# A change to a kernel

A Trainium2 kernel in raw Bass. Each change is traced through the code before it is run; then its result is given, and at the end why.

## The inputs

From the reference program:

~~~python
kernel_name = 'mk_flamingo_gated_d4_seqx_r4_6bbbd5'
~~~

The reference program's inputs, by name, type and shape:

~~~text
x: float32 [8, 256, 256]
ctx_1024: float32 [8, 77, 256]
mask_BxSxS2_bf1: bool [8, 256, 77]
g_xattn: float32 [4]
g_ffn: float32 [4]
L0_xattn_Wq: float32 [256, 256]
L0_xattn_bq: float32 [256]
L0_xattn_Wk: float32 [256, 256]
L0_xattn_bk: float32 [256]
L0_xattn_Wv: float32 [256, 256]
L0_xattn_bv: float32 [256]
L0_xattn_Wo: float32 [256, 256]
L0_xattn_bo: float32 [256]
L0_ffn_router_w: float32 [256, 8]
L0_ffn_router_b: float32 [8]
L0_ffn_sw1: float32 [256, 512]
L0_ffn_sb1: float32 [512]
L0_ffn_sw2: float32 [512, 256]
L0_ffn_sb2: float32 [256]
L0_ffn_rw1: float32 [8, 256, 512]
L0_ffn_rb1: float32 [8, 512]
L0_ffn_rw2: float32 [8, 512, 256]
L0_ffn_rb2: float32 [8, 256]
L1_xattn_Wq: float32 [256, 1024]
L1_xattn_Wkv: float32 [256, 2048]
L1_xattn_Wo: float32 [1024, 256]
L1_xattn_null_kv: float32 [2, 64]
L1_xattn_q_scale: float32 [64]
L1_xattn_k_scale: float32 [64]
L1_xattn_ln_in_g: float32 [256]
L1_xattn_ln_in_b: float32 [256]
L1_xattn_ln_ctx_g: float32 [256]
L1_xattn_ln_ctx_b: float32 [256]
L1_xattn_ln_out_g: float32 [256]
L1_xattn_ln_out_b: float32 [256]
L1_ffn_Wr: float32 [256, 8]
L1_ffn_br: float32 [8]
L1_ffn_W1: float32 [8, 256, 1024]
L1_ffn_b1: float32 [8, 1024]
L1_ffn_W2: float32 [8, 1024, 256]
L1_ffn_b2: float32 [8, 256]
L2_xattn_Wq: float32 [256, 1024]
L2_xattn_bq: float32 [1024]
L2_xattn_Wk: float32 [256, 1024]
L2_xattn_bk: float32 [1024]
L2_xattn_Wv: float32 [256, 1024]
L2_xattn_bv: float32 [1024]
L2_xattn_Wo: float32 [1024, 256]
L2_xattn_bo: float32 [256]
L2_ffn_gate_W: float32 [8, 256]
L2_ffn_gate_b: float32 [8]
L2_ffn_wi_W: float32 [1024, 256]
L2_ffn_wi_b: float32 [1024]
L2_ffn_wo_W: float32 [256, 1024]
L2_ffn_wo_b: float32 [256]
L2_ffn_lora_A: float32 [8, 4, 256]
L2_ffn_lora_B: float32 [8, 1024, 4]
L3_xattn_Wq: float32 [256, 256]
L3_xattn_bq: float32 [256]
L3_xattn_Wk: float32 [256, 256]
L3_xattn_bk: float32 [256]
L3_xattn_Wv: float32 [256, 256]
L3_xattn_bv: float32 [256]
L3_xattn_Wo: float32 [256, 256]
L3_xattn_bo: float32 [256]
L3_ffn_gate_w: float32 [8, 256]
L3_ffn_gate_bias: float32 [8]
L3_ffn_w1: float32 [8, 256, 256]
L3_ffn_w3: float32 [8, 256, 256]
L3_ffn_w2: float32 [8, 256, 256]
L3_ffn_sw1: float32 [512, 256]
L3_ffn_sw3: float32 [512, 256]
L3_ffn_sw2: float32 [256, 512]
~~~

## The kernel

This version passes the check below. Parts that the changes do not touch are left out, as marked.

~~~python
from contextlib import ExitStack
import concourse.bass as bass
import numpy as np
from concourse import mybir
F32 = mybir.dt.float32
F32R = mybir.dt.float32r
U8 = mybir.dt.uint8
I32 = mybir.dt.int32
ACT = mybir.ActivationFunctionType
ALU = mybir.AluOpType
AX = mybir.AxisListType
P = 128
NBATCH = 8
SEQ = 256
D = 256
DC = D // P
TOKENS = NBATCH * SEQ
TILES = TOKENS // P
TPB = SEQ // P
# ... lines 20 to 28 left out
BLOCK = 256
BLOCKS = (2 * TOKENS + 8 * (BLOCK - 1)) // BLOCK
# ... lines 31 to 57 left out
class Step:
    def __init__(self, engine, sem, per=0, base=0):
        self.engine, self.t = engine, Tally(sem, per, base)
    def round(self, i):
        self.t.round(i)
    def did(self, ins):
        self.t.add(ins)
    def then(self, ins):
        self.t.add(ins)
        self.engine.wait_ge(self.t.sem, self.t.value())
# ... lines 68 to 71 left out
def build(nc, dram, out, stages):
    with ExitStack() as whole:
# ... lines 74 to 81 left out
        def resident(name, shape, dt=F32):
            return whole.enter_context(nc.sbuf_tensor(name, shape, dt))
        psum = whole.enter_context(nc.psum_tensor("psum", [P, 8, BANK], F32))
# ... lines 85 to 93 left out
        stats = resident("stats", [P, TILES, 6])
        mv = resident("mv", [P, TILES, 2])
        var = resident("var", [P, TILES])
# ... lines 97 to 103 stand in the diff
        homes.update(rows_room(nc, stages))
# ... lines 105 to 114 stand in the diff
        attentions, expert_layers = stages[0::2], stages[1::2]
        assert all(kind == "a" for kind, n in attentions) and all(kind == "f" for kind, n in expert_layers)
        for (_, a), (_, f), following in zip(attentions, expert_layers, [n for kind, n in attentions[1:]] + [None]):
# ... lines 118 to 133 left out
def own_follows(n):
    return n + 1 < len(ATTN) and ATTN[n + 1]["l2norm"]
def shared_room(nc, stages):
    homes = {}
    for kind, n in stages:
# ... lines 139 to 160 left out
        for rows in takes:
# ... lines 162 to 165 left out
def rows_room(nc, stages):
    homes = {}
    for kind, n in stages:
        cfg = (ATTN if kind == "a" else FFN)[n]
        with ExitStack() as room:
            homes[cfg["name"], "xT"] = room.enter_context(nc.sbuf_tensor(f"{cfg['name']}_xT_home", [P, DC, TOKENS], F32))
    return homes
def query_weights(env, n):
    inner, w = HEADS * ATTN[n]["hd"], env["context_w"]
    names = ["wq"] + (["wqr"] if ATTN[n]["rope"] else [])
    first = 3 if ATTN[n]["hd"] == 16 else 1
    return {k: w[:, (first + j) * DC * inner:(first + j + 1) * DC * inner].rearrange("p (c i) -> p c i", c=DC)
            for j, k in enumerate(names)}
def rows_part(env, n, sb, xn, depth, bank, stated):
# ... lines 180 to 182 left out
    name, own = cfg["name"], cfg["l2norm"]
    xT = env["homes"][name, "xT"]
    banks, places = depth
    sems = {k: env["sem"](f"{name}r_{k}") for k in (
        "loaded", "chain", "var_done", "rstd_done", "once", "stats2", "x_normed", "x_turned", "x_out")}
# ... lines 188 to 195 left out
        step = Step(dve, sems["chain"], base=k)
# ... lines 197 to 201 left out
    def power(pool, k, tiles):
# ... lines 203 to 246 left out
    def turned_out(act, b):
# ... lines 248 to 271 left out
def context_part(env, n, sb, work, weights_loaded, rows):
    cfg = ATTN[n]
    nc, dram, psum, ident = env["nc"], env["dram"], env["psum"], env["ident"]
# ... lines 275 to 278 left out
    own, rope = cfg["l2norm"], cfg["rope"]
# ... lines 280 to 285 left out
    if own:
# ... lines 287 to 300 left out
        source = ctxnT
    else:
# ... lines 303 to 305 left out
        source = env["ctxT"]
# ... lines 307 to 320 left out
    sems = {k: env["sem"](f"{name}c_{k}") for k in (
        "early_in", "loaded", "null_in", "weights_in", "late_in", "chain", "cleared", "k_ready", "k_out", "v_ready", "v_out",
        "shaped", "bias_scaled", "cstats", "cvar_done", "crstd_done", "ctxn_done", "ctx_turned", "ctx_out", "squares",
        "squared", "inverted", "k_normed", "kn_turned", "kn_out")}
# ... lines 325 to 546 left out
    def values_out(dve, j):
# ... lines 548 to 553 left out
        if hd == 16:
            for odd in range(2):
                pairs = lambda v: v.rearrange("p (h o d) -> p h o d", o=2, d=hd)[:, :, odd, :]
# ... lines 557 to 565 left out
        step = Step(dve, sems["chain"])
# ... lines 567 to 573 left out
        step = Step(dve, sems["chain"])
# ... lines 575 to 588 left out
        step = Step(dve, sems["chain"])
# ... lines 590 to 622 left out
    return dict(own=own, load_early=load_early, load=load, load_late=load_late, normalise_start=normalise_start,
# ... lines 624 to 627 left out
                between=hd == 64 and not own, value_parts=len(v_list), rows=rows)
def emit_statistics(nc, dve, source, into, stats_done, var_done, rows=P, tiles=TILES, ready=False):
# ... lines 630 to 640 left out
def front_part(env, pair, n):
# ... lines 642 to 649 left out
    def sb(nm, shape, dt=F32):
        return pair.enter_context(nc.sbuf_tensor(f"{name}_{nm}", shape, dt))
# ... lines 652 to 661 left out
    else:
# ... lines 663 to 665 left out
        HC = UNIT // P
# ... lines 667 to 675 left out
    row = env["context_w"][:, spare_words:spare_words + D] if NB not in (0, E) else None
    if row is not None:
        loads += [(row[:], dram[f"{name}_b2"][NB - 1].partition_broadcast(P))]
    if routed and cfg["shared"]:
        HC = UNIT // P // (2 if cfg["act"] == "silu" else 1)
# ... lines 681 to 688 left out
    sems = {k: env["sem"](f"{name}f_{k}") for k in (
        "loaded", "stored", "chain", "var_done", "rstd_done", "normed", "row_gated", "row_added", "turned", "staged",
        "routed", "logits_out")}
    step = {}
# ... lines 693 to 701 left out
                sems["stored"], 16)
        sp.wait_ge(sems["loaded"], 16 * len(loads))
        if routed:
            sp.wait_ge(sems["stored"], 16 * NBATCH)
    def variance(dve, b):
        chain = step.setdefault("chain", Step(dve, sems["chain"]))
# ... lines 708 to 714 left out
    def power(pool, b):
# ... lines 716 to 743 left out
    def turned_out(act, b, bank):
# ... lines 745 to 770 left out
    f.update(load=load, store=store, variance=variance, power=power, normalise=normalise, turn=turn,
             turned_out=turned_out, route=route, logits_out=logits_out, turned_left=sems["staged"],
             logits_left=sems["logits_out"], gate_row=gate_row if row is not None else None, add_row=add_row)
    return f
def ffn_layer(env, scope, n, following, front):
    cfg = FFN[n]
    nc = env["nc"]
    def sb(name, shape, dt=F32):
        return scope.enter_context(nc.sbuf_tensor(f"{cfg['name']}_{name}", shape, dt))
    routed = cfg.get("routed", False)
    t = dict(front=front, last=following is None)
# ... lines 782 to 788 stand in the diff
        t["xh"], t["xl"] = (env["homes"][cfg["name"], k] for k in ("xh", "xl"))
        t["u3"] = sb("u3", [96, TOKENS], F32R)
    t["work"] = {"ctxnT": sb("spare", [P, DC * NBATCH * CTX])} if following is not None and own_follows(n) else {}
# ... lines 792 to 796 left out
        rows = rows_part(env, following, tables, *t["rows_places"](ATTN[following]), t["stated"])
    ahead = t["ahead"] = None if following is None else context_part(env, following, tables, t["work"], False, rows)
    with nc.Block() as block:
        @block.sync
        def _(sp):
            r_sync(sp)
# ... lines 803 to 810 stand in the diff
            e_gpsimd(pool)
            if ahead:
                t["operands_left"](pool)
# ... lines 814 to 834 left out
class Choice:
    def __init__(self, env, n, sb, sems, logits):
        nc, E = env["nc"], FFN[n]["experts"]
        self.nc, self.sems, self.logits, self.rank = nc, sems, logits, env["rank"]
# ... lines 839 to 846 left out
            self.sems["shifted"], 1)
    def exponentials(self, act):
        act.wait_ge(self.sems["shifted"], 1)
        self.nc.scalar.activation(self.b[:], self.a[:], ACT.Exp).then_inc(self.sems["exped"], 1)
# ... lines 851 to 853 left out
        dve.wait_ge(self.sems["exped"], 1)
# ... lines 855 to 867 left out
def find_rows(env, scope, n, t):
    cfg = FFN[n]
    nc, dram, psum, tg = env["nc"], env["dram"], env["psum"], env["tg"]
    before, ones, counting, marks, codes = (env[k] for k in ("before", "ones", "counting", "marks", "codes"))
    name, E = cfg["name"], cfg["experts"]
    gate = tg[:, 4 + n:5 + n]
    gates, logits, rb = t["gates"], t["front"]["logits"], t["front"]["rb"]
# ... lines 875 to 881 stand in the diff
    m2 = choose.m2
    thresholds, up_to = sb("thresholds", [P, E, 8]), sb("up_to", [P, E, E])
# ... lines 884 to 888 left out
    expert_f, rows_f = sb("expert_f", [P, BLOCKS]), sb("rows_f", [P, 2, TILES])
    consts = [(thresholds[:], dram["thresholds"]), (up_to[:], dram["up_to"]), (block_index[:], dram["block_index"])]
    low_row = sb("low_row", [P, 2 * TILES])
    reached, sums = sb("reached", [P, 2 * TILES]), sb("sums", [P, MARKS])
    source, wrapped = sb("source", [P, 2 * BLOCKS]), sb("wrapped", [P, 2 * BLOCKS])
# ... lines 894 to 900 stand in the diff
    def choose_two(dve, step):
# ... lines 902 to 911 left out
        nc.vector.tensor_tensor(oh1[:], oh1[:], oh2[:], ALU.add).then_inc(sems["chosen"], 1)
        dve.wait_ge(sems["chosen"], 1)
# ... lines 914 to 916 left out
            dve.wait_ge(sems["exped"], 1)
# ... lines 918 to 925 left out
    def place_rows(dve, step):
        pairs, wide = [P, TILES, E], [P, E, E]
        dve.wait_ge(sems["counted"], 1)
# ... lines 929 to 936 left out
        dve.wait_ge(sems["consts"], 16 * len(consts))
# ... lines 938 to 948 left out
        first = totals
        step.then(nc.vector.tensor_tensor(first[:], oh1[:], oh2[:], ALU.subtract))
# ... lines 951 to 957 stand in the diff
        nc.vector.tensor_scalar(t["block_expert"][:], expert_f[:], float(E - 1), None, ALU.min).then_inc(
            sems["blocks_done"], 1)
        t["beside"](dve, "rows")
        return first, have
    def invert_rows(dve, step):
        wide = [P, 2 * TILES, MARKS]
        rows = rows_f[:].rearrange("p k t -> p (k t)")
# ... lines 965 to 969 left out
            sems["coded"], 1)
        t["beside"](dve, "reached")
        dve.wait_ge(sems["chain"], step.t.value())
        for q in range(4):
# ... lines 974 to 976 left out
            nc.vector.tensor_tensor(same_row[:, some, :], low_row[:, some].unsqueeze(2).to_broadcast([P, 8, P]),
                                    counting[:, 0:P].unsqueeze(1).to_broadcast([P, 8, P]), ALU.is_equal).then_inc(
                                        sems["same"], 1)
        t["beside"](dve, "same")
    def decode_rows(dve, step):
# ... lines 982 to 990 stand in the diff
        first, spare = place_rows(dve, step)
# ... lines 992 to 999 left out
        pe.wait_ge(sems["chosen"], 1)
# ... lines 1001 to 1003 left out
                         stop=True).then_inc(sems["counted"], 1)
    def sum_codes(pe):
        pe.wait_ge(sems["coded"], 1)
        for j in range(2 * TILES):
            if j % 8 == 0:
                pe.wait_ge(sems["same"], j // 8 + 1)
            last = nc.tensor.matmul(psum[:, 7, 0:MARKS], same_row[:, j, :], at_least[:, j, :], start=(j == 0),
                                    stop=(j == 2 * TILES - 1))
        last.then_inc(sems["summed"], 1)
    t.update(count_chosen=count_chosen, sum_codes=sum_codes)
    return sync, vector
def choose_low_rank(env, scope, n, t):
# ... lines 1016 to 1018 left out
    def sb(nm, shape, dt=F32):
        return scope.enter_context(nc.sbuf_tensor(f"{name}_{nm}_sb", shape, dt))
    sems = {k: env["sem"](f"{name}_{k}") for k in ("chain", "shifted", "exped", "masked")}
    choose = Choice(env, n, sb, sems, t["front"]["logits"])
    um = t["um"] = sb("um", [P, TILES, 96])
    t.update(exponentials=choose.exponentials, masked=sems["masked"])
# ... lines 1025 to 1027 left out
        step = Step(dve, sems["chain"])
# ... lines 1029 to 1038 left out
def experts(env, scope, n, t):
    cfg = FFN[n]
    nc, dram, psum, x, ident, front = env["nc"], env["dram"], env["psum"], env["x"], env["ident"], t["front"]
    name, U = cfg["name"], cfg["units"]
    HC = UNIT // P
    xT, xh, xl, u3 = front["xT"], t["xh"], t["xl"], t["u3"]
    gate = env["tg"][:, 4 + n:5 + n]
    def sb(nm, shape, dt=F32):
        return scope.enter_context(nc.sbuf_tensor(f"{name}_{nm}_sb", shape, dt))
# ... lines 1048 to 1058 left out
    sems = {k: env["sem"](f"{name}x_{k}") for k in (
        "bias_in", "lora_in", "x_high", "x_low", "w1_high", "w1_low", "w2_high", "w2_low", "lora_high", "lora_low",
        "u_turned", "u_high", "u_low", "hidden", "product", "activated", "lowered", "added", "stated")}
# ... lines 1062 to 1083 left out
    def tensor(pe):
# ... lines 1085 to 1092 left out
        def first(u, c):
# ... lines 1094 to 1164 left out
    def vector(dve):
        def low(out, whole, part, sem):
            nc.vector.tensor_tensor(out, whole, part.bitcast(F32), ALU.subtract).then_inc(sems[sem], 1)
# ... lines 1168 to 1177 left out
        def first(u, c):
# ... lines 1179 to 1209 left out
    def operands_left(engine):
        engine.wait_ge(sems["product"], 4 * U * CHUNKS + PROD0)
    def banks_left(pe):
        pe.wait_ge(sems["activated"], HC * U * CHUNKS + HC)
        pe.wait_ge(sems["added"], 4 * U * CHUNKS + ADD0)
    def stated(dve, tiles):
        dve.wait_ge(sems["stated"], tiles)
# ... lines 1217 to 1223 stand in the diff
        act.sem_inc(sems["activated"], HC)
    def vector_credits(dve):
        dve.sem_inc(sems["lowered"], LOW0)
        dve.sem_inc(sems["added"], ADD0)
    return sync, gpsimd, tensor, scalar, vector, (tensor_credits, scalar_credits, vector_credits)
# ... lines 1229 to 1235 stand in the diff
    HC = HB // 2 if silu else HB
    func = {"gelu": ACT.Gelu, "relu": ACT.Relu, "silu": ACT.Silu}[cfg["act"]]
    shared = cfg["shared"]
    FIRST = (NBATCH // 2 + (shared == 1)) if shared else 0
# ... lines 1240 to 1252 stand in the diff
        return scope.enter_context(nc.sbuf_tensor(f"{name}_{nm}_sb", shape, dt))
    w1 = [sb(f"w1_{k}", [P, DC, UNIT]) for k in range(DEPTH * per_expert)]
    w2 = [sb(f"w2_{k}", [P, HC, D]) for k in range(DEPTH * per_expert)]
# ... lines 1256 to 1258 left out
    xT_all = t["front"]["xT"]
    PER_UNIT = 32
# ... lines 1261 to 1273 stand in the diff
        free = [w1[2][:].rearrange("p c i -> p (c i)"), w1[3][:].rearrange("p c i -> p (c i)"),
                w2[1][:].rearrange("p h d -> p (h d)"), w2[2][:].rearrange("p h d -> p (h d)")]
        return (lambda tile: free[tile // 4][:, tile % 4 * D:(tile % 4 + 1) * D]), (1, None), lambda b: psum[:, 7, :]
    def stated(dve, tiles):
        dve.wait_ge(sems["stated"], tiles)
    def batch_tiles(b):
        return slice(b * TPB, (b + 1) * TPB)
# ... lines 1281 to 1285 left out
    sems = {k: env["sem"](f"{name}x_{k}") for k in (
        ["stated", "output_stored", *(f"row_in{s}" for s in range(DEPTH)), "turned", "turned_out", "hidden_out", "multiplied", "result_out",
         "combined", "silu_out", "rows_in0", "hid_ready", "w1_high", "w1_low", "w2_high", "w2_low",
         "block_low", "rounded", "lowered", "rows_in1", "stored0", "stored1"]
        + [f"{kind}_in{k}" for k in range(DEPTH * per_expert) for kind in "wb"] + [f"gathered{k}" for k in range(RING)])}
    OUT = 1 if silu else HB
    MULTIPLIED0, HIDDEN0, RESULT0, STORED0, READY0 = 2, 2 * OUT, 1, 16, 2 * HB
    hid_ready = sems["hid_ready"]
    U0, R0 = len(HEAD) * shared, len(HEAD)
    hid_ps = lambda k: psum[:, 2 * k:2 * k + 2, :].rearrange("p b (m s) -> p (b m) s", s=BLOCK)
    y_ps = [psum[:, 4 + q, 0:D] for q in range(BT)]
# ... lines 1297 to 1305 stand in the diff
            body(b, b // DEPTH, b % DEPTH, BLOCKS - 1 - b)
    def begins(b):
# ... lines 1308 to 1315 left out
    def earlier(b, i, s):
        return (b - 1, i, s - 1) if s else (b - 1, i - 1, DEPTH - 1)
    def uses(i, s):
# ... lines 1319 to 1325 stand in the diff
            engine.wait_ge(sems[f"row_in{s}"], i * 16 + 16)
            last = nc.vector.tensor_tensor(result[s % 2][:], psum[:, 4:4 + BT, 0:D],
                                           b2_row[s][:].unsqueeze(1).to_broadcast([P, BT, D]), ALU.add)
        last.then_inc(sems["result_out"], 1)
# ... lines 1330 to 1336 stand in the diff
            units = [expert * per_expert + u for u in range(per_expert)]
            for u, unit in enumerate(units):
                k = s * per_expert + u
# ... lines 1340 to 1345 stand in the diff
            expert, units = what
            if b2_row:
                sp.dma_start(b2_row[s][:], dram[f"{name}_b2"][bass.ds(expert, 1), :].to_broadcast([P, D])).then_inc(
                    sems[f"row_in{s}"], 16)
            for u, unit in enumerate(units if not silu else []):
                k = s * per_expert + u
                sp.dma_start(b1[k][:], dram[f"{name}_b1"][:, bass.ds(unit, 1), :]).then_inc(sems[f"b_in{k}"], 16)
        sp.wait_ge(t["blocks_done"], 1)
        for b in range(DEPTH):
            biases(weights(b, b, False), b)
        sp.wait_ge(sems["turned"], 1)
        if t["ahead"]:
# ... lines 1358 to 1369 stand in the diff
            if shared:
                sp.wait_ge(sems["result_out"], R0 + BLOCKS + max(0, b + 1 - len(HEAD)) + RESULT0)
            sp.dma_start(env["out"][b].rearrange("(h p) d -> p h d", p=P), x[:, batch_tiles(b), :]).then_inc(
                sems["output_stored"], 16)
        sp.wait_ge(sems["output_stored"], 16 * NBATCH)
    t["store_output"] = store_output
    def gpsimd(pool):
# ... lines 1377 to 1383 stand in the diff
                column = t["token_of"][:, b * BT + h:b * BT + h + 1]
# ... lines 1385 to 1404 stand in the diff
            for m in range(HB):
# ... lines 1406 to 1409 left out
        def result_products(r, terms, begin, end):
            if begin:
                pe.wait_ge(sems["result_out"], r + RESULT0)
# ... lines 1413 to 1416 left out
                                            stop=(end and j == len(parts) - 1))
# ... lines 1418 to 1424 stand in the diff
                                               block_rows[s % 2][:, h, c * P:(c + 1) * P], ident[:])
            last.then_inc(sems["turned"], 1)
        def first(b, i, s, u):
# ... lines 1428 to 1430 left out
            if u == 0:
                pe.wait_ge(sems["block_low"], b + 1 + 2)
# ... lines 1433 to 1456 left out
        def body(b, i, s, ahead):
            for u in range(per_expert):
                if u + 1 < per_expert:
                    first(b, i, s, u + 1)
                elif ahead:
                    first(b + 1, *later(i, s, 1), 0)
                if u == per_expert - 1 and ahead >= 2:
                    turn(b + 2, *later(i, s, 2))
                second(b, i, s, u)
# ... lines 1466 to 1476 left out
        shared_blocks(TAIL, U0 + BLOCKS * per_expert, R0 + BLOCKS)
    def scalar(act):
# ... lines 1479 to 1485 stand in the diff
            nc.scalar.activation(hidden_h[q][:], hidden[q][:], ACT.Copy).then_inc(sems["rounded"], 1)
        def activate(v, q, bias):
            if silu:
                act.wait_ge(hid_ready, v * HB + (HC + READY0))
                nc.scalar.activation(silus[q][:], hid_ps(q)[:, 0:HC, :], func).then_inc(sems["silu_out"], 1)
# ... lines 1491 to 1500 left out
        def body(b, i, s, ahead):
            for u in range(per_expert):
                k, v = s * per_expert + u, b * per_expert + u
                if not silu:
                    act.wait_ge(sems[f"b_in{k}"], i * 16 + 16)
                activate(v + U0, k % 2, None if silu else b1[k])
                if u == 0 and not begins(b) and ahead >= 1:
                    take(b + 1, (s + 1) % 2)
                if silu:
                    round_hidden(v + U0, k % 2)
                if follows(ahead, u, 2):
                    round_, k2 = unit_later(i, s, u, 2)
                    act.wait_ge(sems[f"w_in{k2}"], round_ * PER_UNIT + PER_UNIT)
                    act.wait_ge(hid_ready, (v + U0) * HB + (HB + READY0))
                    nc.scalar.activation(w1h[k % 2][:], w1[k2][:], ACT.Copy).then_inc(sems["w1_high"], 1)
                if u == 0 and RESULT_ON_ACT and not begins(b):
                    take_result(act, *earlier(b, i, s))
                if W2_HIGH_ON_ACT and not (begins(b) and u == 0) and follows(ahead, u, 1):
                    round_, k1 = unit_later(i, s, u, 1)
                    act.wait_ge(sems["multiplied"], v + (U0 + MULTIPLIED0))
                    nc.scalar.activation(w2h[(k + 1) % 2][:], w2[k1][:], ACT.Copy).then_inc(sems["w2_high"], 1)
# ... lines 1522 to 1535 left out
    def gated(dve, v, q):
        dve.wait_ge(sems["silu_out"], v + 1)
        dve.wait_ge(hid_ready, v * HB + (HB + READY0))
        dve.wait_ge(sems["multiplied"], v + (MULTIPLIED0 - 1))
        nc.vector.tensor_tensor(hidden[q][:], silus[q][:], hid_ps(q)[:, HC:HB, :], ALU.mult).then_inc(
            sems["hidden_out"], 1)
    def shared_result(dve, b, v0):
        dve.wait_ge(sems["multiplied"], v0 + shared + MULTIPLIED0)
        where = slice(b * BT, (b + 1) * BT)
        nc.vector.scalar_tensor_tensor(x[:, where, :], psum[:, 4:4 + BT, 0:D], gate, x[:, where, :],
                                       ALU.mult, ALU.add).then_inc(sems["result_out"], 1)
# ... lines 1547 to 1570 left out
    def vector(dve):
        def shared_block(b, v0):
            for u in range(shared if silu else 0):
                gated(dve, v0 + u, (v0 + u) % 2)
            shared_result(dve, b, v0)
        def low(out, whole, part, sem):
# ... lines 1577 to 1583 stand in the diff
                if silu:
                    gated(dve, v + U0, q)
                    if not begins(b) and ahead >= 1:
                        split_block(b + 1, (s + 1) % 2)
                    dve.wait_ge(sems["rounded"], v + 1)
                else:
                    dve.wait_ge(sems["hidden_out"], v * OUT + (U0 * OUT + OUT + HIDDEN0))
                    nc.vector.tensor_copy(hidden_h[q][:], hidden[q][:]).then_inc(sems["rounded"], 1)
                    dve.wait_ge(sems["rounded"], v + 1)
                low(hidden_l[q], hidden[q], hidden_h[q], "lowered")
                if u == 0 and not silu and not begins(b) and ahead >= 1:
                    split_block(b + 1, (s + 1) % 2)
                if follows(ahead, u, 2):
                    dve.wait_ge(sems["w1_high"], v + 3)
                    low(w1l[q], w1[unit_later(i, s, u, 2)[1]], w1h[q], "w1_low")
                if u == 0 and not RESULT_ON_ACT and not begins(b):
                    take_result(dve, *earlier(b, i, s))
                if follows(ahead, u, 1):
                    raw = w2[unit_later(i, s, u, 1)[1]]
                    if not W2_HIGH_ON_ACT and not (begins(b) and u == 0):
                        round_, k1 = unit_later(i, s, u, 1)
                        dve.wait_ge(sems[f"w_in{k1}"], round_ * PER_UNIT + PER_UNIT)
                        dve.wait_ge(sems["multiplied"], v + (U0 + MULTIPLIED0))
                        nc.vector.tensor_copy(w2h[1 - q][:], raw[:]).then_inc(sems["w2_high"], 1)
                    dve.wait_ge(sems["w2_high"], v + 2)
# ... lines 1609 to 1620 stand in the diff
            gated(dve, 6, 0)
            shared_result(dve, 2, 4)
# ... lines 1623 to 1637 left out
        if not RESULT_ON_ACT:
            take_result(dve, BLOCKS - 1, (BLOCKS - 1) // DEPTH, (BLOCKS - 1) % DEPTH)
# ... lines 1640 to 1646 stand in the diff
            until = 2 * TILES if k + 1 == len(TAIL) else COMBINED[k]
            for j in range(combined, until):
                combine(j)
            combined = until
        ahead = t["ahead"] if t["ahead"] and t["ahead"]["between"] else None
# ... lines 1652 to 1656 left out
                ahead["rows"]["variance"](dve, j // 4 - 1, batch_tiles(j // 4 - 1))
            if ahead and j >= 8 and j % 4 == 0:
                ahead["rows"]["normalise"](dve, j // 4 - 2, j // 4 - 2)
        if not t["last"]:
            dve.wait_ge(sems["combined"], 2 * TILES)
            nc.vector.bn_stats(env["stats"][:, TILES - 1, :], x[:, TILES - 1, :]).then_inc(sems["stated"], 1)
        if ahead:
            ahead["rows"]["variance"](dve, NBATCH - 1, batch_tiles(NBATCH - 1))
# ... lines 1665 to 1667 left out
    def operands_left(engine):
        engine.wait_ge(sems["multiplied"], UNITS + MULTIPLIED0)
# ... lines 1670 to 1677 stand in the diff
    def scalar_credits(act):
        act.sem_inc(sems["hidden_out"], HIDDEN0)
        act.sem_inc(sems["turned_out"], 2)
    def vector_credits(dve):
        dve.sem_inc(sems["result_out"], RESULT0)
        dve.sem_inc(sems["block_low"], 2)
    return sync, gpsimd, tensor, scalar, vector, (tensor_credits, scalar_credits, vector_credits)
def attention_layer(env, scope, n, front):
# ... lines 1686 to 1691 left out
    def sb(nm, shape, dt=F32):
        return scope.enter_context(nc.sbuf_tensor(f"{name}_{nm}_sb", shape, dt))
# ... lines 1694 to 1701 left out
def first_rows_and_keys(env, scope, n):
    nc, dram, psum, x, g_all = env["nc"], env["dram"], env["psum"], env["x"], env["g_all"]
    name = ATTN[n]["name"]
    half_way = NBATCH // 2
    def sb(name_, shape, dt=F32):
        return scope.enter_context(nc.sbuf_tensor(f"{name}_{name_}", shape, dt))
    sems = {k: env["sem"](f"{name}s_{k}") for k in ("stated", "tables_in", "iota_made", "iota_out", "chain", "ctx_in", "wk_in", "wv_in", "ident_in", "rank_in",
                                                    "gates_in", "made", "tanhed")}
    x_in = [env["sem"](f"{name}s_x_in{b}") for b in range(NBATCH)]
    before, ones, counting, marks, codes = (env[k] for k in ("before", "ones", "counting", "marks", "codes"))
    position = sb("position", [P, 1])
    xn = sb("xn", [P, TILES, D])
    rows = rows_part(env, n, sb, lambda tile: xn[:, tile, :], (2, None), lambda b: psum[:, b % 2, :],
                     lambda dve, tiles: dve.wait_ge(sems["stated"], tiles))
    here = context_part(env, n, sb, {}, True, rows)
    weights = context_weights(env, n)
    batch_tiles = lambda b: slice(b * TPB, (b + 1) * TPB)
    with nc.Block() as block:
# ... lines 1720 to 1732 left out
            sp.dma_start(before[:], dram["before"]).then_inc(sems["tables_in"], 16)
# ... lines 1734 to 1743 left out
                rows["power"](pool, b, batch_tiles(b))
# ... lines 1745 to 1774 left out
        def _(dve):
            here["key_scales"](dve)
            for b in range(NBATCH + 1):
                if b < NBATCH:
                    dve.wait_ge(x_in[b], 16)
                    for tile in range(b * TPB, (b + 1) * TPB):
                        nc.vector.bn_stats(env["stats"][:, tile, :], x[:, tile, :]).then_inc(sems["stated"], 1)
# ... lines 1782 to 1785 left out
                here["values_out"](dve, j)
            step = Step(dve, sems["chain"])
# ... lines 1788 to 1793 stand in the diff
    cfg = ATTN[n]
    nc, dram, psum, x, ident, tg = env["nc"], env["dram"], env["psum"], env["x"], env["ident"], env["tg"]
    name, hd, keys, inner, NC = cfg["name"], cfg["hd"], cfg["keys"], t["inner"], t["NC"]
    xT, keysT, values = t["xT"], t["keysT"], t["values"]
    rope, own, mask = cfg["rope"], cfg["l2norm"], cfg["mask"]
    small = hd == 16
    gate = tg[:, n:n + 1]
    HALF = HEADS // 2
# ... lines 1802 to 1807 left out
    def sb(nm, shape, dt=F32):
        return scope.enter_context(nc.sbuf_tensor(f"{name}_{nm}_sb", shape, dt))
# ... lines 1810 to 1812 left out
    shifted = None if own else [sb(f"shifted{i}", [P, HALF, keys]) for i in range(2)]
# ... lines 1814 to 1848 left out
    sems = {k: env["sem"](f"{name}l_{k}") for k in (
        "loaded", "made", "q_ready", "q_out", "q_done", "sq_ready", "sq_copied", "sq_turned", "sq_out", "q_inverted",
        "scored", "s_free", "chain", "shift", "exped", "probs", "turned", "pt_out", "multiplied", "att_out",
        "y_ready", "y_out", "inv_spread", "inv_out", "topped", "row_added", "gated_row", "wo_in", "stats", "var_done", "rstd_done", "applied", "gained", "added")}
# ... lines 1853 to 1895 left out
    uses = []
# ... lines 1897 to 2451 left out
~~~

## The check

Each version is built for the chip and then run in the instruction-level simulator with its race detector on. The run must end, and the outputs must be finite and agree with the reference within bounds. A version can fail by a data race, a semaphore race, a deadlock, NaN or inf, wrong values, a read of memory that it has not written, or a refusal by the build. The simulator fills memory that was never written with NaN and refuses most reads of bytes that still belong to an earlier tile.

## Change 1, to the kernel above

~~~diff
--- before.py
+++ after.py
@@ -97,7 +97,7 @@
         rstd = resident("rstd", [P, TILES])
         before, ones = resident("before", [P, P]), resident("ones", [P, P])
         counting, marks = resident("counting", [P, P + 1]), resident("marks", [P, MARKS])
-        codes = resident("codes", [P, 2 * TILES])
+        codes, pads = resident("codes", [P, 2 * TILES]), resident("pads", [P, 2 * BLOCKS])
         context_w = resident("context_w", [P, 4 * DC * D * 2])
         homes = shared_room(nc, stages)
         resident("arena", [P, ARENA])
@@ -105,10 +105,11 @@
         resident("rows_room", [P, DC * TOKENS])
         env = dict(nc=nc, context_w=context_w, homes=homes, dram=dram, sem=sem, psum=psum, x=x, ident=ident, half=half, zero=zero, half32=half32, ctxT=ctxT, tg=tg,
                    rank=rank, stats=stats, mv=mv, var=var, rstd=rstd, before=before, ones=ones, counting=counting,
-                   marks=marks, codes=codes)
+                   marks=marks, codes=codes, pads=pads)
         if any(kind == "f" and FFN[n].get("routed") for kind, n in stages):
             env["normed_x"] = nc.dram_tensor("normed_x", (TOKENS, D), F32, kind="Internal").ap()
             env["sorted_y"] = nc.dram_tensor("sorted_y", (BLOCKS * BLOCK, D), F32, kind="Internal").ap()
+            env["slots"] = nc.dram_tensor("slots", (2 * TOKENS + BLOCKS * BLOCK, D), F32, kind="Internal").ap()
         env["context_ready"] = False
         env["out"] = out
         env["g_all"] = g_all
@@ -782,7 +783,7 @@
     if routed:
         t["xn_all"] = front["xn_all"]
         t["gates"] = sb("gates", [P, TILES, cfg["experts"]])
-        t["rows"] = sb("rows", [P, 2 * TILES], I32)
+        t["rows"] = sb("rows", [P, 2 * TILES], I32) if own_follows(n) else None
         t["chosen_gates"] = sb("chosen_gates", [P, 2, TILES])
         t["block_expert"] = sb("block_expert", [P, BLOCKS], I32)
     else:
@@ -803,8 +804,10 @@
             e_sync(sp)
             if ahead:
                 t["operands_left"](sp)
+                t["slots_left"](sp)
                 ahead["load_late"](sp)
             else:
+                t["slots_left"](sp)
                 t["store_output"](sp)
         @block.gpsimd
         def _(pool):
@@ -875,7 +878,7 @@
     def sb(nm, shape, dt=F32):
         return scope.enter_context(nc.sbuf_tensor(f"{name}_{nm}_sb", shape, dt))
     sems = {k: env["sem"](f"{name}_{k}") for k in (
-        "consts", "chain", "shifted", "exped", "coded", "same", "summed", "table_done", "chosen", "counted",
+        "consts", "chain", "shifted", "exped", "coded", "same", "summed", "table_done", "slots_done", "chosen", "counted",
         "rows_done", "blocks_done")}
     choose = Choice(env, n, sb, sems, logits)
     a, b, c, oh1, oh2 = choose.a, choose.b, choose.c, choose.oh1, choose.oh2
@@ -894,7 +897,10 @@
     at_least = env["homes"][name, "at_least"]
     same_row = t["xn_all"][:].rearrange("p t d -> p (t d)").rearrange("p (j r) -> p j r", r=P)
     t["token_of"] = sb("token_of", [P, 2 * BLOCKS], I32)
-    t.update({k: sems[k] for k in ("rows_done", "blocks_done", "table_done")}, exponentials=choose.exponentials)
+    direct = t["direct"] = not own_follows(n)
+    if direct:
+        t["slot_of"], unfilled = sb("slot_of", [P, 2 * BLOCKS], I32), sb("unfilled", [P, 2 * BLOCKS])
+    t.update({k: sems[k] for k in ("rows_done", "blocks_done", "table_done", "slots_done")}, exponentials=choose.exponentials)
     def sync(sp):
         for dst, src in consts:
             sp.dma_start(dst, src).then_inc(sems["consts"], 16)
@@ -951,7 +957,8 @@
         for k, choice in enumerate((first, oh2)):
             step.then(nc.vector.tensor_tensor(have[:], other[:], choice[:], ALU.mult))
             step.then(nc.vector.tensor_reduce(rows_f[:, k, :], have[:], AX.X, ALU.add))
-        nc.vector.tensor_copy(t["rows"][:], rows_f[:].rearrange("p k t -> p (k t)")).then_inc(sems["rows_done"], 1)
+        if not direct:
+            nc.vector.tensor_copy(t["rows"][:], rows_f[:].rearrange("p k t -> p (k t)")).then_inc(sems["rows_done"], 1)
         step.then(nc.vector.tensor_tensor(past[:], block_index[:], ends[:].unsqueeze(1).to_broadcast([P, BLOCKS, E]),
                                           ALU.is_ge))
         step.then(nc.vector.tensor_reduce(expert_f[:], past[:], AX.X, ALU.add))
@@ -982,9 +989,14 @@
         dve.wait_ge(sems["summed"], 1)
         step.then(nc.vector.tensor_copy(sums[:], psum[:, 7, 0:MARKS]))
         step.then(nc.vector.tensor_tensor(source[:], sums[:, 0:MARKS - 1], sums[:, 1:MARKS], ALU.subtract))
+        if direct:
+            step.did(nc.vector.tensor_scalar(unfilled[:], source[:], 0.0, None, ALU.is_equal))
         step.then(nc.vector.tensor_scalar(source[:], source[:], -1.0, 0.0, ALU.add, ALU.max))
         step.then(nc.vector.tensor_scalar(wrapped[:], source[:], float(TOKENS), -float(TOKENS), ALU.is_ge, ALU.mult))
         nc.vector.tensor_tensor(t["token_of"][:], source[:], wrapped[:], ALU.add).then_inc(sems["table_done"], 1)
+        if direct:
+            step.then(nc.vector.tensor_tensor(unfilled[:], unfilled[:], env["pads"][:], ALU.mult))
+            nc.vector.tensor_tensor(t["slot_of"][:], source[:], unfilled[:], ALU.add).then_inc(sems["slots_done"], 1)
     def vector(dve):
         step = Step(dve, sems["chain"])
         choose_two(dve, step)
@@ -1217,7 +1229,8 @@
     def rows_places(attention):
         ring = h32[:].rearrange("p h s -> p (h s)")
         return (lambda tile: ring[:, tile % 8 * D:(tile % 8 + 1) * D]), (2, 4), lambda b: psum[:, b % 2, :]
-    t.update(operands_left=operands_left, banks_left=banks_left, stated=stated, rows_places=rows_places)
+    t.update(operands_left=operands_left, banks_left=banks_left, stated=stated, rows_places=rows_places,
+             slots_left=lambda sp: None)
     def tensor_credits(pe):
         pe.sem_inc(sems["product"], PROD0)
     def scalar_credits(act):
@@ -1229,7 +1242,7 @@
 def routed_experts(env, scope, n, t):
     cfg = FFN[n]
     nc, dram, psum, x, ident = env["nc"], env["dram"], env["psum"], env["x"], env["ident"]
-    xs, ys = env["normed_x"], env["sorted_y"]
+    xs, ys, slots = env["normed_x"], env["sorted_y"], env["slots"]
     name, per_expert = cfg["name"], cfg["per_expert"]
     HB = UNIT // P
     silu = cfg["act"] == "silu"
@@ -1240,13 +1253,14 @@
     HEAD = range(0, FIRST)
     TAIL = range(FIRST, NBATCH if shared else 0)
     SUMS_AT = FIRST - 1 if shared == 1 else 5
-    COMBINED = (1, 7) if shared == 1 else (4, 12, 20)
+    COMBINED = (1, 7)
+    BETWEEN = (0, 2, 8, 14, 20, 26, 32, 32)
     gate, zero = env["tg"][:, 4 + n:5 + n], env["zero"][:]
     BT = BLOCK // P
     DEPTH = 4 // per_expert
     ROWS_IN = 16 * BT
-    own = own_follows(n)
-    RING = 8 if own else 16
+    own, direct = own_follows(n), t["direct"]
+    LEAD = 4
     W2_HIGH_ON_ACT = True
     RESULT_ON_ACT = not cfg["bias_rows"]
     def sb(nm, shape, dt=F32):
@@ -1261,13 +1275,17 @@
     home = lambda k: [env["homes"][name, f"{k}{q}"] for q in range(2)]
     hidden_h, hidden_l, block_rows = home("hidden_h"), home("hidden_l"), home("block_rows")
     w1h, w1l, w2h, w2l = home("w1h"), home("w1l"), home("w2h"), home("w2l")
-    block_T = [sb(f"block_T{s}", [P, DC, BLOCK]) for s in range(2)]
     block_h = [sb(f"block_h{s}", [P, DC, BLOCK], F32R) for s in range(2)]
     block_l = [sb(f"block_l{s}", [P, DC, BLOCK], F32R) for s in range(2)]
     hidden = [sb(f"hidden{s}", [P, HC, BLOCK]) for s in range(2)]
     silus = [sb(f"silus{s}", [P, HC, BLOCK]) for s in range(2)] if silu else None
     result = [sb(f"result{s}", [P, BT, D]) for s in range(2)]
-    gathered = [w1[j // 4][:].rearrange("p c i -> p (c i)")[:, j % 4 * D:(j % 4 + 1) * D] for j in range(RING)]
+    pairs = [v[:, c, :].rearrange("p (h d) -> p h d", d=D) for v in w1[0:2 if own else len(w1)] for c in range(DC)]
+    if direct:
+        pairs += [v[:, k:k + BT, :] for v in w2 for k in range(0, HC, BT)] + [v[:] for v in result]
+        pairs += [v[:].bitcast(F32).rearrange("p c (h d) -> p (c h) d", d=D) for v in block_h]
+    RING = min(len(pairs), 2 * NBATCH) if direct else len(pairs) * BT
+    gathered = [pairs[j // BT][:, j % BT, :] for j in range(RING)] if not direct else None
     def rows_places(attention):
         if not attention["l2norm"]:
             return (lambda tile: t["xn_all"][:, tile, :]), (4, None), lambda b: psum[:, b % 4, :]
@@ -1297,9 +1315,9 @@
     turn_ps = lambda s: psum[:, 6 + s, :].rearrange("p (c s) -> p c s", c=DC)
     def run(engine, body):
         rounds = (BLOCKS - max(DEPTH, 3)) // DEPTH
-        for b in range(DEPTH):
-            body(b, 0, b, max(DEPTH, 3))
-        with engine.Fori(1, rounds) as i:
+        for b in range(LEAD):
+            body(b, b // DEPTH, b % DEPTH, max(DEPTH, 3))
+        with engine.Fori(LEAD // DEPTH, rounds) as i:
             for s in range(DEPTH):
                 body(i * DEPTH + s, i, s, max(DEPTH, 3))
         for b in range(DEPTH * rounds, BLOCKS):
@@ -1319,7 +1337,10 @@
         return i * (DEPTH // 2) + s // 2
     def take_result(engine, b, i, s):
         engine.wait_ge(sems["multiplied"], b * per_expert + (per_expert + U0 + MULTIPLIED0))
-        engine.wait_ge(sems[f"stored{s % 2}"], uses(i, s) * 16 + STORED0)
+        if not direct:
+            engine.wait_ge(sems[f"stored{s % 2}"], uses(i, s) * 16 + STORED0)
+        elif not (isinstance(b, int) and b < 2):
+            engine.wait_ge(sems[f"stored{s % 2}"], uses(i, s) * (16 * BT))
         if RESULT_ON_ACT:
             last = nc.scalar.activation(result[s % 2][:], psum[:, 4:4 + BT, 0:D], ACT.Copy)
         else:
@@ -1330,7 +1351,7 @@
     def sync(sp):
         if own:
             t["ahead"]["load_early"](sp)
-        for s in range(2):
+        for s in range(0 if direct else 2):
             sp.dma_start(ys[s * BLOCK:s * BLOCK + P, :], env["ctxT"][:, 0, 0:D]).then_inc(sems[f"stored{s}"], 16)
         def weights(b, s, freed):
             expert = sp.value_load(t["block_expert"][0:1, bass.ds(b, 1)], min_val=0, max_val=cfg["experts"] - 1)
@@ -1340,6 +1361,8 @@
                 if freed:
                     sp.wait_ge(sems["w2_low"], (b - DEPTH) * per_expert + (u + 1))
                 sp.dma_start(w1[k][:], dram[f"{name}_w1"][unit]).then_inc(sems[f"w_in{k}"], 16)
+                if freed and direct and not silu and u == per_expert - 1:
+                    sp.wait_ge(sems["result_out"], (b - DEPTH) + (R0 + 1 + RESULT0))
                 sp.dma_start(w2[k][:], dram[f"{name}_w2"][unit]).then_inc(sems[f"w_in{k}"], 16)
             return expert, units
         def biases(what, s):
@@ -1358,12 +1381,28 @@
             t["ahead"]["load"](sp)
         def body(b, i, s, ahead):
             what = weights(b + DEPTH, s, True) if ahead >= DEPTH else None
-            sp.wait_ge(sems["result_out"], b + (R0 + 1 + RESULT0))
-            sp.dma_start(ys[bass.ds(b * BLOCK, BLOCK), :].rearrange("(h p) d -> p h d", p=P),
-                         result[s % 2][:]).then_inc(sems[f"stored{s % 2}"], 16)
+            if not direct:
+                sp.wait_ge(sems["result_out"], b + (R0 + 1 + RESULT0))
+                sp.dma_start(ys[bass.ds(b * BLOCK, BLOCK), :].rearrange("(h p) d -> p h d", p=P),
+                             result[s % 2][:]).then_inc(sems[f"stored{s % 2}"], 16)
             if what:
                 biases(what, s)
         run(sp, body)
+        if direct:
+            for s in range(2):
+                sp.wait_ge(sems[f"stored{s}"], 16 * BT * len(range(s, BLOCKS, 2)))
+            for j in range(RING):
+                load_slots(sp, j)
+    def load_slots(sp, j):
+        b, k = divmod(j, 2)
+        first = k * TOKENS + b * SEQ
+        sp.dma_start(pairs[j % RING], slots[first:first + SEQ, :].rearrange("(h p) d -> p h d", p=P)).then_inc(
+            sems[f"gathered{j % RING}"], 16)
+    def slots_left(sp):
+        for j in range(RING if direct else 2 * NBATCH, 2 * NBATCH):
+            b, k = divmod(j - RING, 2)
+            sp.wait_ge(sems["combined"], (b * TPB + TPB - 1) * 2 + k + 1)
+            load_slots(sp, j)
     def store_output(sp):
         for b in range(NBATCH):
             sp.wait_ge(sems["combined"], (b + 1) * 2 * TPB)
@@ -1377,7 +1416,7 @@
         if own:
             t["ahead"]["normalise_power"](pool)
         pool.wait_ge(t["table_done"], 1)
-        for b in range(BLOCKS):
+        def gather(b):
             if b >= 2:
                 pool.wait_ge(sems["turned"], b - 1)
             for h in range(BT):
@@ -1385,20 +1424,35 @@
                 nc.gpsimd.indirect_dma_start(block_rows[b % 2][:, h, :], None, xs,
                                              bass.IndirectOffsetOnAxis(ap=column, axis=0)).then_inc(
                                                  sems[f"rows_in{b % 2}"], 16)
+        def scatter(b):
+            pool.wait_ge(sems["result_out"], b + (R0 + 1 + RESULT0))
+            for h in range(BT):
+                column = t["slot_of"][:, b * BT + h:b * BT + h + 1]
+                nc.gpsimd.indirect_dma_start(slots, bass.IndirectOffsetOnAxis(ap=column, axis=0),
+                                             result[b % 2][:, h, :], None).then_inc(sems[f"stored{b % 2}"], 16)
+        if direct:
+            for b in range(4):
+                gather(b)
+            pool.wait_ge(t["slots_done"], 1)
+            for b in range(BLOCKS):
+                if b + 4 < BLOCKS:
+                    gather(b + 4)
+                scatter(b)
+            rows = t["ahead"]["rows"] if t["ahead"] and t["ahead"]["between"] else None
+            for b in range(NBATCH if rows else 0):
+                rows["power"](pool, b, batch_tiles(b))
+            return
+        for b in range(BLOCKS):
+            gather(b)
         for s in range(2):
             pool.wait_ge(sems[f"stored{s}"], STORED0 + 16 * len(range(s, BLOCKS, 2)))
-        rows = t["ahead"]["rows"] if t["ahead"] and t["ahead"]["between"] else None
         for j in range(2 * TILES):
             if j >= RING:
                 pool.wait_ge(sems["combined"], j - RING + 1)
-            if rows and j >= 8 and j % 4 == 0:
-                rows["power"](pool, j // 4 - 2, batch_tiles(j // 4 - 2))
             col = (j % 2) * TILES + j // 2
             nc.gpsimd.indirect_dma_start(gathered[j % RING], None, ys,
                                          bass.IndirectOffsetOnAxis(ap=t["rows"][:, col:col + 1], axis=0)).then_inc(
                                              sems[f"gathered{j % RING}"], 16)
-        for b in range(NBATCH - 2 if rows else NBATCH, NBATCH):
-            rows["power"](pool, b, batch_tiles(b))
     def tensor(pe):
         def hidden_products(v, q, terms):
             pe.wait_ge(sems["hidden_out"], v * OUT - OUT + HIDDEN0)
@@ -1418,7 +1472,7 @@
             last.then_inc(sems["multiplied"], 1)
         def turn(b, i, s):
             pe.wait_ge(sems[f"rows_in{s % 2}"], uses(i, s) * ROWS_IN + ROWS_IN)
-            pe.wait_ge(sems["turned_out"], b + 1)
+            pe.wait_ge(sems["block_low"], b + 1)
             for c in range(DC):
                 for h in range(BT):
                     last = nc.tensor.transpose(turn_ps(s % 2)[:, c, h * P:(h + 1) * P],
@@ -1479,7 +1533,6 @@
         def take(b, s):
             act.wait_ge(sems["turned"], b + 1)
             act.wait_ge(sems["block_low"], b + 1)
-            nc.scalar.activation(block_T[s][:], turn_ps(s), ACT.Copy)
             nc.scalar.activation(block_h[s][:], turn_ps(s), ACT.Copy).then_inc(sems["turned_out"], 1)
         def round_hidden(v, q):
             act.wait_ge(sems["hidden_out"], v + (1 + HIDDEN0))
@@ -1577,7 +1630,8 @@
             nc.vector.tensor_tensor(out[:], whole[:], part[:].bitcast(F32), ALU.subtract).then_inc(sems[sem], 1)
         def split_block(b, s):
             dve.wait_ge(sems["turned_out"], b + 1 + 2)
-            low(block_l[s], block_T[s], block_h[s], "block_low")
+            nc.vector.tensor_tensor(block_l[s][:], turn_ps(s), block_h[s][:].bitcast(F32), ALU.subtract).then_inc(
+                sems["block_low"], 1)
         def body(b, i, s, ahead):
             for u in range(per_expert):
                 v, q = b * per_expert + u, (s * per_expert + u) % 2
@@ -1609,12 +1663,18 @@
                     low(w2l[1 - q], raw, w2h[1 - q], "w2_low")
         def combine(j):
             tile, k = divmod(j, 2)
-            dve.wait_ge(sems[f"gathered{j % RING}"], 16 * (j // RING + 1))
+            if direct:
+                pair = tile // TPB * 2 + k
+                dve.wait_ge(sems[f"gathered{pair % RING}"], 16 * (pair // RING + 1))
+                row = pairs[pair % RING][:, tile % TPB, :]
+            else:
+                dve.wait_ge(sems[f"gathered{j % RING}"], 16 * (j // RING + 1))
+                row = gathered[j % RING]
             if j:
                 dve.wait_ge(sems["combined"], j)
             if j and k == 0 and not t["last"]:
                 nc.vector.bn_stats(env["stats"][:, tile - 1, :], x[:, tile - 1, :]).then_inc(sems["stated"], 1)
-            nc.vector.scalar_tensor_tensor(x[:, tile, :], gathered[j % RING],
+            nc.vector.scalar_tensor_tensor(x[:, tile, :], row,
                                            t["chosen_gates"][:, k, tile:tile + 1], x[:, tile, :],
                                            ALU.mult, ALU.add).then_inc(sems["combined"], 1)
         if silu:
@@ -1640,7 +1700,19 @@
         if shared:
             dve.wait_ge(sems["result_out"], R0 + BLOCKS + RESULT0)
         combined = 0
-        for k, b in enumerate(TAIL):
+        for k, b in enumerate(TAIL if silu else []):
+            for u in range(shared):
+                v = k * shared + u
+                gated(dve, U0 + BLOCKS * per_expert + v, v % 2)
+                if u == 0 and k:
+                    dve.wait_ge(sems["result_out"], R0 + BLOCKS + k + RESULT0)
+                for j in range(combined, BETWEEN[v]):
+                    combine(j)
+                combined = BETWEEN[v]
+            if combined:
+                dve.wait_ge(sems["combined"], combined)
+            shared_result(dve, b, U0 + (BLOCKS + k) * per_expert * 1 + k * (shared - per_expert))
+        for k, b in enumerate([] if silu else TAIL):
             shared_block(b, U0 + BLOCKS * per_expert + k * shared)
             if k:
                 dve.wait_ge(sems["result_out"], R0 + BLOCKS + k + 1 + RESULT0)
@@ -1670,8 +1742,9 @@
     def banks_left(pe):
         pe.wait_ge(sems["hidden_out"], UNITS * OUT + HIDDEN0)
         pe.wait_ge(sems["result_out"], RESULTS + RESULT0)
-        pe.wait_ge(sems["turned_out"], BLOCKS + 2)
-    t.update(operands_left=operands_left, banks_left=banks_left, stated=stated, rows_places=rows_places)
+        pe.wait_ge(sems["block_low"], BLOCKS + 2)
+    t.update(operands_left=operands_left, banks_left=banks_left, stated=stated, rows_places=rows_places,
+             slots_left=slots_left)
     def tensor_credits(pe):
         pe.sem_inc(sems["multiplied"], MULTIPLIED0)
         pe.sem_inc(hid_ready, READY0)
@@ -1788,6 +1861,8 @@
             dve.wait_ge(sems["iota_out"], 1)
             step.did(nc.vector.tensor_scalar(marks[:], counting[:, 0:MARKS], float(P), None, ALU.mult))
             step.then(nc.vector.tensor_scalar(position[:], counting[:, P:P + 1], 1.0, None, ALU.add))
+            step.then(nc.vector.tensor_scalar(env["pads"][:], marks[:, 0:2 * BLOCKS], float(2 * TOKENS - 1), position[:],
+                                              ALU.add, ALU.add))
             step.then(nc.vector.tensor_scalar(codes[:], counting[:, 0:2 * TILES], float(P), position[:], ALU.mult, ALU.add))
             step.then(nc.vector.tensor_scalar(counting[:, 0:P], counting[:, 0:P], -float(P), None, ALU.add))
 def attend(env, scope, n, t, front):
~~~

### Trace

**Step 1. The hunks, in order.**
- 97: adds resident `pads` [P, 2*BLOCKS].
- 105: exports `pads`; adds DRAM `slots`, 2*TOKENS + BLOCKS*BLOCK rows.
- 782: `rows` exists only when `own_follows(n)`.
- 803, 1217: `slots_left(sp)` before `load_late` or `store_output`; a no-op for the dense layer.
- 875, 894: `slots_done`, `direct`, `slot_of`, `unfilled`.
- 951: `rows_done` only when not direct.
- 982: builds `slot_of`.
- 1229–1297: `BETWEEN`, `LEAD`, `pairs`, `RING`; `block_T` goes; `run` peels four blocks.
- 1319–1377: `stored*` waits; the `ys` store moves out of the direct path; a `result_out` wait in `weights`; `load_slots`.
- 1377: pool interleaves `gather` and `scatter`.
- 1418, 1479, 1577, 1670: PSUM banks 6 and 7 are released by `block_low`; DVE reads `turn_ps` directly.
- 1609, 1640: `combine` reads `pairs`; a new silu tail.
- 1788: fills `pads`.

**Step 2. Sizes.** BLOCKS = (4096 + 8*255)//256 = 23, so 46 columns. `source` is [P, 46] and is `sums[:, 0:MARKS - 1]` minus its shift, so MARKS = 47 and `marks[:, 0:46]` fits. The old ring had four D-wide rows per w1, so 2*UNIT = 4*256 and UNIT = 512, HB = 4. A routed layer trades 4096 bytes of `block_T` for at most about 0.5 KiB of tables. Other layers grow by 184 bytes; their total cannot be formed.

**Step 3. Do slots collide, or miss a row?** `codes` = col*128 + p + 1, so a filled entry gives `source` = k*2048 + token after the -1. `pads` = 128j + 4095 + p + 1 = 4096 + 128j + p; the last is 4096 + 45*128 + 127 = 9983, against 4096 + 5888 = 9984 rows. An empty entry has code 0, `unfilled` 1 and `source` clamped to 0, so it goes to its own pad row. All indices are distinct, as the Trainium skill's DMA page asks of a scatter. Each of the 4096 real rows is some choice's row, and only those are read.

**Step 4. Is the table built in order?** `unfilled` is issued with `step.did`, then `source` is overwritten in place by the next DVE instruction. That is write-after-read on one engine, same elements, same direction, with no wait between. The `then` that follows waits for both increments, so the multiply sees a finished `unfilled`. `pads` is read there; it was written in the first Block with `step.then`, after `position`'s `then` had also covered `marks`. The pool closes the other side with `pool.wait_ge(t["slots_done"], 1)`.

**Step 5. Can `result` be overwritten while being scattered?** Block b' waits for `uses(i, s) * (16 * BT)` = 32*(b'//2). b'=2 needs 32 on stored0, both scatters of block 0. b'=3 needs 32 on stored1. b'=22 needs 352, the eleven earlier even blocks. Each scatter adds 16, two per block. The next pair on that semaphore is issued only after `result_out` of block b+2, which itself followed the full count, so no partial count meets a wait. The removed credit of 16 and its STORED0 wait leave together on this path.

**Step 6. Does the pool cycle?** Order: g0..g3, g4, s0, g5, s1. g(b+4) needs `turned` b+3, i.e. `turn(b+2)`, which PE issues in body(b) before `second(b)`. Taking result b needs s(b-2), which stands behind g(b+2), needing blocks 0..b turned; `turn(b)` is in body(b-2). No edge points forward. At b=18 the last gather, 22, goes out and only scatters remain.

**Step 7. Banks 6 and 7.** PE `turn(b)` now waits `block_low` >= b + 1; with credit 2 that is b-1 splits, blocks 0..b-2. The split of b-2 waited for `turned_out`, so ACT's read of the bank is over too. Turn(0) and turn(1) pass on the credit. `turn(b+2)` in body(b) needs split b, which `first(b, ...)` already required. The split has one PSUM input and one SBUF input, legal under the PSUM page's one-PSUM-tensor limit. `banks_left` follows with BLOCKS + 2.

**Step 8. `weights` and the lost store wait.** In the silu path sp no longer waits on `result_out`, but raw w1 and w2 are still guarded by `w2_low`. In the non-silu path the new wait stands at block b's result, before `biases` rewrites `b2_row[s]`, as before. Could it cycle? With two units per expert, ACT's `w_in` wait in body(b+1), u=0 is for unit (b+2, 0), loaded before the wait. With one unit it is block b+3, loaded in body(b-1).

**Step 9. `run` with LEAD 4.** DEPTH 4: rounds = 4, blocks 0–3, 4–15, 16–22, as before. DEPTH 2: rounds = 10, 0–3, Fori(2, 10) gives 4–19, then 20–22. Every block once.

**Step 10. Are `pairs` free when loaded?** Silu: 8 from w1, 4 from w2, 2 `result`, 2 `block_h` = 16; non-silu has 20, cut to 16. RING is 16, so `slots_left` loops over nothing. sp first waits for `16 * BT * len(range(s, BLOCKS, 2))`, 384 and 352: all scattered, so every routed product, split and result read is over. That also orders `slots` writes before the loads. `combine` index pair = batch*2 + k matches `divmod(j, 2)`, first = k*TOKENS + b*SEQ. The shared products' operands are in lines left out.

**Step 11. The silu tail.** The eight `BETWEEN` values imply four tail blocks of two units. k=2 combines 14..25 after results k=0,1; tile 12 is combined before batch 6's shared sum, which then waits `combined` 26, and addition commutes. k=3 combines 26..31, tiles 14 and 15 before `shared_result` of batch 7. The index expression reduces to U0 + BLOCKS*per_expert + k*shared. Is an early reader harmed? `store_output` waits for `result_out` too, count R0 + 23 + 4 + 1 at b=7. But `bn_stats` of tile 14 runs at `combine(30)`, before batch 7's sum, and tile 15's waits only for `combined`. Both are under `not t["last"]`. If a silu layer with shared units were not last, stats would be wrong. `store_output` exists only in `routed_experts`, so the last layer is routed; the configuration itself is left out.

**Step 12. Remaining waits.** `rows_done` loses its increment in direct layers; the one printed reader of `rows`, the old ring, is behind `return`. Pool `power` now follows all scatters, in the same batch order as DVE's `variance`; nothing before it waits for combine.

**Step 13. Weighing.** No printed line gives a certain fault. The riskiest new access is sp loading into `result` and `block_h`, closed by the full `stored` counts. The standing risk is Step 11 if the silu layer is followed by another, which would give wrong statistics or a race on x; the tail's order, with the store waiting for `result_out`, fits a last layer. The forecast is a pass.

Verdict before the run: it passes the check (chance of passing: 70 in 100).

### Result

The version failed with a data race.

~~~text
PsumBankConflict: PSUM bank conflict (core 0): DVE READ(psum) and the earlier PE WRITE(psum) both use PSUM bank 1, partitions 0-31, and nothing orders them: the earlier instruction is PE instruction #9040 and engine DVE is only synchronized with PE instructions through #9032.
Prior Instruction I-18745 :  PE Matmult out=[dt.float32@psum_set+768:[[4096, 128], [1, 256]]] in=[dt.float32@f3_xT_home_set+3072:[[4096, 128], [1, 256]], dt.float32@f3_w1s_1_set+896:[[1024, 128], [1, 128]]] start_tensor_calc=False stop_tensor_calc=True tile_size=(128, 128) tile_position=(0, 0)  update:S[f3x_hid_ready]++1
Current Instruction I-19576 : DVE TensorTensor wait:S[f3x_multiplied]>=32 out=[dt.float32@f3_hidden0_sb_set:[[512, 128], [1, 512]]] in=[dt.float32@f3_silus0_sb_set:[[512, 128], [1, 512]], dt.float32@psum_set+512:[[4096, 128], [1, 512]]] op=AluOpType.mult  update:S[f3x_hidden_out]++1
~~~

## Trying a fix

The DVE line is `gated` waiting `multiplied` >= 32. With MULTIPLIED0 = 2 its unit is v = 31, which is U0 + BLOCKS * per_expert = 8 + 23, the first tail unit. It reads psum+512, bank 1, and `silus0`: half 0. The earlier PE line writes psum+768, also bank 1, from `w1s_1`: unit 32 of batch 4. `gated` waits only for unit 31's `hid_ready`, hence PE #9032, eight matmuls before #9040. The old `shared_block` picked the half by `(v0 + u) % 2`, so unit 31 used half 1. The new silu tail passes `v % 2`, relative to the tail, and 31 is odd, so every tail unit takes the wrong half. The half must come from the absolute unit number, as PE does and the left-out ACT lines likely do. The other printed `gated` calls already agree.

~~~diff
--- before.py
+++ after.py
@@ -1704,5 +1704,5 @@
             for u in range(shared):
                 v = k * shared + u
-                gated(dve, U0 + BLOCKS * per_expert + v, v % 2)
+                gated(dve, U0 + BLOCKS * per_expert + v, (U0 + BLOCKS * per_expert + v) % 2)
                 if u == 0 and k:
                     dve.wait_ge(sems["result_out"], R0 + BLOCKS + k + RESULT0)
~~~

Unit 31's `gated` now reads bank 3 and `silus1`, which its `silu_out` and `hid_ready` waits cover, and unit 32 takes half 0. No count, order or space changes. The remaining risk lies in what the stop hid: the `slots` loads into `pairs`, the interleaved `combine` calls and the final stores. Their printed waits agree, and batches 6 and 7 only change the order of additions. Chance of passing: 83 in 100.

The patched version passed the check.

The run confirms that the parity of the absolute unit number was the only thing the check required here. The patch cures the fault: each product now reads its own unit's half, with no wait or count added. It gives up nothing of the change, and no other printed call needs it. That PE and ACT pick the tail's half this way rests on the message and left-out lines. The patched version was not run on a chip.

## Why change 1 failed

The rule is the one on the Trainium skill's PSUM page: two engines on one bank and quadrant at once raise `PSUM_COLLISION`, and colliding reads mostly get wrong data. A count on `hid_ready` protects a read only in the half which that unit filled. Before the change `shared_block` kept the two together, with `v0 + u` giving both the count and the parity. A chip would be harmed, and the half read is also the wrong unit's.

The trace in hindsight. Step 11 went wrong. It followed `BETWEEN`, reduced the `shared_result` index and checked the combine order, but did not evaluate the last argument of `gated(dve, U0 + BLOCKS * per_expert + v, v % 2)`. Step 13's forecast of a pass rested on that gap: it named only the tail's order as the standing risk.

The printed `shared_block`, whose silu tail calls this loop replaces, has `(v0 + u) % 2`. `BLOCKS` = 23 was already in Step 2, and `gated(dve, 6, 0)` with `shared_result(dve, 2, 4)` shows `shared` = 2, so U0 = 4*2 = 8. The two parities differ whenever `per_expert` is odd. Its value for f3 is not printed in the code, but nothing printed excludes 1, and Step 9 itself ran DEPTH 4, which is `per_expert` = 1. The message's wait for 32 later settles it, since unit 31 is 8 + 23 * 1.

Step 11's other worry, early `bn_stats` in a silu layer that is not last, is still in the patched version with the same order. The check found no fault there; whether such a layer exists is not printed.

To carry over. When a loop that picks a double-buffered PSUM slot is rewritten around a local counter, evaluate the slot index against the global counter that the waits use, with the parity of the offset (here 8 + 23).
